# A change to a kernel

A Trainium2 kernel in raw Bass. Each change is traced through the code before it is run; then its result is given, and at the end why.

## The inputs

From the reference program:

~~~python
kernel_name = 'mk_dlrm_tower_d1_rec_r8_18ee69'
~~~

The reference program's inputs, by name, type and shape:

~~~text
dense_ctx: float32 [1024, 16]
ids: int32 [1024, 39]
tbl_0: float32 [12500, 16]
tbl_1: float32 [1250, 16]
tbl_2: float32 [12500, 16]
tbl_3: float32 [12500, 16]
tbl_4: float32 [12500, 16]
tbl_5: float32 [125000, 16]
tbl_6: float32 [1250, 16]
tbl_7: float32 [1250, 16]
tbl_8: float32 [1000, 16]
tbl_9: float32 [1000, 16]
tbl_10: float32 [12500, 16]
tbl_11: float32 [1250, 16]
tbl_12: float32 [1250, 16]
tbl_13: float32 [12500, 16]
tbl_14: float32 [12500, 16]
tbl_15: float32 [12500, 16]
tbl_16: float32 [12500, 16]
tbl_17: float32 [125000, 16]
tbl_18: float32 [125000, 16]
tbl_19: float32 [1000, 16]
tbl_20: float32 [1000, 16]
tbl_21: float32 [1250, 16]
tbl_22: float32 [1000, 16]
tbl_23: float32 [1000, 16]
tbl_24: float32 [12500, 16]
tbl_25: float32 [12500, 16]
tbl_26: float32 [125000, 16]
tbl_27: float32 [1250, 16]
tbl_28: float32 [12500, 16]
tbl_29: float32 [1250, 16]
tbl_30: float32 [1250, 16]
tbl_31: float32 [1250, 16]
tbl_32: float32 [125000, 16]
tbl_33: float32 [125000, 16]
tbl_34: float32 [12500, 16]
tbl_35: float32 [12500, 16]
tbl_36: float32 [125000, 16]
tbl_37: float32 [125000, 16]
tbl_38: float32 [12500, 16]
W_top1: float32 [400, 512]
b_top1: float32 [512]
W_top2: float32 [512, 256]
b_top2: float32 [256]
W_top3: float32 [256, 1]
L0_rec_f0: float32 [1521, 128]
L0_rec_f1: float32 [4992, 128]
L0_rec_f2: float32 [4992, 128]
~~~

## The kernel

This version passes the check below. Parts that the changes do not touch are left out, as marked.

~~~python
import concourse.bass as bass
from concourse import mybir
from contextlib import ExitStack
F32 = mybir.dt.float32
F32R = mybir.dt.float32r
I32 = mybir.dt.int32
ALU = mybir.AluOpType
ACT = mybir.ActivationFunctionType
AX = mybir.AxisListType
BATCH = 1024
FIELDS = 39
DIM = 16
CROSS = 128
DENSE = 16
HID1 = 512
HID2 = 256
DENSE3 = 64 + DENSE
TILE_B = 128
TILES = BATCH // TILE_B
TILE_COLS = TILE_B * DIM
GROUP_COLS = 512
GROUPS = TILE_COLS // GROUP_COLS
ROWS = 128
SLOTS = TILE_COLS // ROWS
SLOTS_G = SLOTS // GROUPS
SLOT_B = ROWS // DIM
SHIFTS = (FIELDS + 1) // 2
PER_CHUNK = 3
CHUNKS = -(-SHIFTS // PER_CHUNK)
PAIR_ROWS = PER_CHUNK * FIELDS
TURNED_ROWS = PAIR_ROWS + CHUNKS - 1
PLACES = CHUNKS + 1
SHIFT_DMAS = PER_CHUNK + CHUNKS
UNITS = -(-FIELDS // 4)
RING = 5
VECTOR_UNITS = (2, 5, 8)
SCALAR_UNITS = tuple(u for u in range(UNITS) if u not in VECTOR_UNITS)
ORDER = (*range(1, CHUNKS), 0)
BY_VECTOR = 11
PRODUCTS_IN_PHASE = ((0, 1), (2, 3), (4, 5), (6,))
FIRST_LAYER_AT = ({1: 0, 4: 1, 7: 2}, {3: 3, 7: 4}, {2: 5, 5: 6}, {})
# ... lines 42 to 46 left out
TURN_EMB_AT = ((6, 7), (7, 1), (7, 4), (7, 8))
COPY_X0T_AT = ((6, 9), (7, 1), (7, 6), (7, 9))
REPEAT_AT = 6
GATHER_FROM = 9
GATHERS = 3
GRAM_AT = {i: ((i + 2) % SLOTS, 3) for i in range(SLOTS)} | {1: (4, 4), 2: (4, 8)}
COPY_GRAM_AT = {i: ((i + 2) % SLOTS, 6) for i in range(SLOTS)} | {0: (4, 1), 1: (4, 6), 2: (4, 9)}
THIRD_LAYER_FROM = (1, 8)
COPY_S3_AT = (3, 4)
X2_RING = 4
SPREAD_RING = 4
PAIRS = (FIELDS + 1) // 2
EMPTY_PLACE = FIELDS
HEAD = (SLOTS - GATHER_FROM) * GATHERS
def unit_fields(u):
    return 4 * u, min(4 * u + 4, FIELDS)
def chunk_rows(k):
    return len(range(k, SHIFTS, CHUNKS)) * FIELDS
def cin_tower(nc, ids, tables, ident, block_mask, w0a, w0b, w1, w2, dense_t, wt1, wt1d, bt1, wt2, bt2, wt3, out):
    with ExitStack() as ctx:
        def sb(name, shape, dt=F32):
            return ctx.enter_context(nc.sbuf_tensor(name, shape, dt))
        def bank(name):
            return ctx.enter_context(nc.psum_tensor(name, [128, 512], F32))
        def sem(name):
            return ctx.enter_context(nc.semaphore(name))
        eye = sb("eye", [128, 128])
        mask = sb("mask", [128, SLOT_B])
        W0 = sb("W0", [PAIR_ROWS, CHUNKS, CROSS])
# ... lines 76 to 81 left out
        idx = sb("idx", [128, FIELDS], I32)
        emb = sb("emb", [128, TURNED_ROWS * DIM])
        x0T = sb("x0T", [128, TILE_COLS])
# ... lines 85 to 91 left out
        S = sb("S", [128, 3, BATCH])
        with nc.sbuf_tensor("shifted", [128, 2, PLACES, GROUP_COLS], F32) as shifted:
# ... lines 94 to 100 left out
        dense3_raw = x0T[0:DENSE3, 0:BATCH].rearrange("p (h c) -> p h c", h=2)
        WT1d3_raw = sb("WT1d3_raw", [DENSE3, HID1])
        WT1_raw = emb[:, 0:3 * HID1].rearrange("p (c n) -> p c n", c=3)
        WT2_raw = x0T[:, BATCH:2 * BATCH].rearrange("p (c n) -> p c n", c=2)
# ... lines 105 to 114 left out
        SPLITS = ([(S[:, c, 0:512], Sh[0][:, c, :], Sl[0][:, c, :], every) for c in range(3)]
# ... lines 116 to 120 left out
        SPLIT_HIGH_AT = {11: (0, 1), 12: (2, 3), 13: (4, 5, 6), 14: (7, 8), 15: (9, 10)}
        SPLIT_LOW_AT = ((12, 3), (12, 4), (13, 3), (13, 4), (14, 2), (14, 3), (14, 4), (15, 2))
        w0_a = shifted[0:PAIR_ROWS, 0, 0:CHUNKS, 0:CROSS]
        w0_b = shifted[0:PAIR_ROWS, 1, 0:CHUNKS, 0:CROSS]
        ring = [bank(f"ring{i}") for i in range(RING)]
        x1_ps = bank("x1_ps")
        misc_ps = bank("misc_ps")
        gram_ps = bank("gram_ps")
        weights_in = sem("weights_in")
# ... lines 130 to 133 left out
        w0_summed = sem("w0_summed")
        ones_set = sem("ones_set")
        empty_set = sem("empty_set")
        idx_in = sem("idx_in")
        gathered = sem("gathered")
        emb_copied = sem("emb_copied")
        emb_turned = sem("emb_turned")
        x0T_copied = sem("x0T_copied")
        shifted_in = [sem("shifted_in0"), sem("shifted_in1")]
        x0r_turned = sem("x0r_turned")
        x0r_copied = sem("x0r_copied")
        first_products = sem("first_products")
        products_made = sem("products_made")
# ... lines 147 to 171 left out
        NS = len(SCALAR_UNITS)
        NV = len(VECTOR_UNITS)
# ... lines 174 to 177 left out
        def group_in(t, g):
            return shifted_in[g % 2], (t * (GROUPS // 2) + g // 2 + 1) * SHIFT_DMAS * 16
        def scaled_before(u, slot):
# ... lines 181 to 183 left out
        E = FIELDS * DIM
        copies = ((emb[:, E:2 * E], emb[:, 0:E]), (emb[:, 2 * E:3 * E], emb[:, 0:E]),
                  (emb[:, 3 * E:TURNED_ROWS * DIM], emb[:, 0:TURNED_ROWS * DIM - 3 * E]))
        def copy_x0T_round(r, bank):
            return (x0T[0:TURNED_ROWS, :].rearrange("f (b d) -> f d b", d=DIM)[:, 4 * r:4 * r + 4, :],
                    bank[0:TURNED_ROWS, :].rearrange("f (d b) -> f d b", d=4))
        def tiles(eng, body):
            body(0, True, 2)
            with eng.Fori(1, TILES - 2) as t:
                body(t, False, 2)
            body(TILES - 2, False, 1)
            body(TILES - 1, False, 0)
        block = ctx.enter_context(nc.Block())
        @block.sync
        def _(sp):
            sp.dma_start(eye[:], ident).then_inc(weights_in, 16)
            sp.dma_start(mask[:], block_mask).then_inc(weights_in, 16)
            sp.dma_start(w0_a, w0a).then_inc(weights_in, 16)
            sp.dma_start(w0_b, w0b).then_inc(weights_in, 16)
            sp.dma_start(W2[:], w1).then_inc(w1_in, 16)
            def shift_group(t, g):
                n = t * GROUPS + g
                p = g % 2
                if g == 0:
                    if isinstance(t, int) and t == 0:
                        sp.wait_ge(w0_summed, 1)
                    sp.wait_ge(x0T_copied, (t + 1) * 4)
                if not (isinstance(n, int) and n < 2):
                    sp.wait_ge(pairs_used, (n - 1) * CHUNKS)
                    sp.wait_ge(x0r_turned, n - 1)
                cols = slice(g * GROUP_COLS, (g + 1) * GROUP_COLS)
                for i in range(PER_CHUNK):
                    start = -CHUNKS * i % FIELDS
                    sp.dma_start(shifted[i * FIELDS:(i + 1) * FIELDS, p, 0, :], x0T[start:start + FIELDS, cols]
                                 ).then_inc(shifted_in[p], 16)
                for o, k in enumerate(ORDER):
                    sp.dma_start(shifted[0:chunk_rows(k), p, o + 1, :], x0T[k:k + chunk_rows(k), cols]
                                 ).then_inc(shifted_in[p], 16)
            def body(t, first, left):
                for g in range(GROUPS):
                    shift_group(t, g)
                    if first and g == 1:
                        sp.wait_ge(w1_low, 1)
                        sp.dma_start(W2[:], w2).then_inc(w1_in, 16)
            tiles(sp, body)
            sp.wait_ge(pairs_used, TILES * GROUPS * CHUNKS)
            sp.wait_ge(x0r_turned, TILES * GROUPS)
            for dst, src in ((WT1_raw, wt1), (WT1d3_raw[:], wt1d), (dense3_raw, dense_t), (WT2_raw, wt2),
                             (BT1[:], bt1), (BT2[:], bt2), (WT3[:], wt3)):
                sp.dma_start(dst, src).then_inc(tower_in, 16)
            sp.wait_ge(y_copied, 1)
            sp.dma_start(out, y).then_inc(y_out, 16)
            sp.wait_ge(y_out, 16)
        @block.gpsimd
        def _(pool):
            def load_idx(t):
                if not isinstance(t, int) or t > 0:
                    pool.wait_ge(gathered, t * FIELDS * 16)
                pool.dma_start(idx[:], ids[:, bass.ds(t, 1), :].rearrange("p t f -> p (t f)")
                               if not isinstance(t, int) else ids[:, t, :]).then_inc(idx_in, 16)
            def idx_loaded(t):
                pool.wait_ge(idx_in, (t + 1) * 16)
            def rows_gathered(t):
                pool.wait_ge(gathered, (t + 1) * FIELDS * 16)
            def gather(t, fields):
                for f in fields:
                    pool.indirect_dma_start(
                        emb[:, f * DIM:(f + 1) * DIM], None, tables[f],
                        bass.IndirectOffsetOnAxis(ap=idx[:, f:f + 1], axis=0)).then_inc(gathered, 16)
            def make_products(t, g, numbers):
                n = t * GROUPS + g
                for o in numbers:
                    if isinstance(n, int) and n * CHUNKS + o < BY_VECTOR:
                        continue
                    if o == 0 or isinstance(n, int) and n * CHUNKS + o == BY_VECTOR:
                        pool.wait_ge(*group_in(t, g))
                    rows = chunk_rows(ORDER[o])
                    pool.tensor_tensor(shifted[0:rows, g % 2, o + 1, :], shifted[0:rows, g % 2, 0, :],
                                       shifted[0:rows, g % 2, o + 1, :], ALU.mult).then_inc(products_made, 1)
            def repeat(c):
                pool.tensor_copy(*copies[c]).then_inc(emb_copied, 1)
            def make_spread(t, i):
                slot = t * SLOTS + i
                g, j = divmod(i, SLOTS_G)
                if j == 0:
                    pool.wait_ge(x0r_copied, t * GROUPS + g + 1)
                if not isinstance(slot, int) or slot >= SPREAD_RING:
                    pool.wait_ge(gram_made, slot - SPREAD_RING + 1)
                pool.tensor_tensor(
                    spread[:, i % SPREAD_RING, :, :],
                    x0r[:, g % 2, j, :].unsqueeze(2).to_broadcast([128, FIELDS + 1, SLOT_B]),
                    mask[:].unsqueeze(1).to_broadcast([128, FIELDS + 1, SLOT_B]),
                    ALU.mult).then_inc(spread_made, 1)
            def split_high(numbers):
                for n in numbers:
                    if n == 0:
                        pool.wait_ge(pairs_used, TILES * GROUPS * CHUNKS)
                        pool.wait_ge(x0r_turned, TILES * GROUPS)
                        pool.wait_ge(x1_low, 2 * TILES * GROUPS)
                        pool.wait_ge(s3_copied, TILES)
                    elif n == 3:
                        pool.wait_ge(tower_in, 7 * 16)
                    whole, high = SPLITS[n][0:2]
                    pool.tensor_copy(high, whole).then_inc(tower_high, 1)
            load_idx(0)
            idx_loaded(0)
            gather(0, range(FIELDS - 4))
            pool.memset(x0r[:, :, :, FIELDS:FIELDS + 1], 1.0).then_inc(ones_set, 1)
            pool.memset(scaled[:, :, EMPTY_PLACE // 2, :, EMPTY_PLACE % 2], 0.0).then_inc(empty_set, 1)
            gather(0, range(FIELDS - 4, FIELDS))
            pool.wait_ge(emb_turned, 4)
            load_idx(1)
            idx_loaded(1)
            gather(1, range(HEAD))
            pool.wait_ge(weights_in, 64)
            pool.wait_ge(ones_set, 1)
            def body(t, first, left):
                for i in range(SLOTS):
                    behind, phase = divmod(i + 6, GROUPS)
                    if behind < GROUPS or left:
                        make_products(t + behind // GROUPS, behind % GROUPS, PRODUCTS_IN_PHASE[phase])
                    if i < REPEAT_AT and left:
                        gather(t + 1, range(HEAD + GATHERS * i, HEAD + GATHERS * (i + 1)))
                    if i == REPEAT_AT and left:
                        rows_gathered(t + 1)
                    if i == GATHER_FROM and left > 1:
                        idx_loaded(t + 2)
                        pool.wait_ge(emb_turned, (t + 2) * 4)
                    make_spread(t, i)
                    if i == REPEAT_AT and left:
                        for c in range(len(copies)):
                            repeat(c)
                        if left > 1:
                            load_idx(t + 2)
                    if i >= GATHER_FROM and left > 1:
                        gather(t + 2, range(GATHERS * (i - GATHER_FROM), GATHERS * (i - GATHER_FROM + 1)))
                    if not left:
                        split_high(SPLIT_HIGH_AT.get(i, ()))
            tiles(pool, body)
        @block.scalar
        def _(act):
            act.wait_ge(w1_in, 16)
            nc.scalar.activation(W1h[:], W2[:].rearrange("p f m -> p (f m)"), ACT.Copy).then_inc(w1_high, 1)
            def copy_x0T(t, rounds=range(4)):
                for r in rounds:
                    act.wait_ge(emb_turned, t * 4 + r + 1)
                    if r == 0:
                        act.wait_ge(shifted_in[0], t * (GROUPS // 2) * SHIFT_DMAS * 16)
                        act.wait_ge(shifted_in[1], t * (GROUPS // 2) * SHIFT_DMAS * 16)
                    nc.scalar.activation(*copy_x0T_round(r, misc_ps), ACT.Copy).then_inc(x0T_copied, 1)
            def copy_x0r(t, g):
                n = t * GROUPS + g
                act.wait_ge(x0r_turned, n + 1)
                if isinstance(n, int) and n < 2:
                    act.wait_ge(ones_set, 1)
                else:
                    act.wait_ge(vector_scaled, (n - 1) * SLOTS_G * NV)
                    act.wait_ge(spread_made, (n - 1) * SLOTS_G)
                nc.scalar.activation(x0r[:, g % 2, :, 0:FIELDS],
                                     misc_ps[:, 0:SLOTS_G * FIELDS].rearrange("p (j f) -> p j f", f=FIELDS),
                                     ACT.Copy).then_inc(x0r_copied, 1)
# ... lines 345 to 361 left out
            def copy_gram(t, i):
                slot = t * SLOTS + i
                act.wait_ge(gram_made, slot + 1)
                if i == 0 and not (isinstance(t, int) and t == 0):
                    act.wait_ge(s3_copied, 2 * t)
                nc.scalar.activation(gram[:, :, i * SLOT_B:(i + 1) * SLOT_B],
                                     gram_ps[:, 0:(FIELDS + 1) * SLOT_B].rearrange("p (f b) -> p f b", b=SLOT_B),
                                     ACT.Copy).then_inc(gram_copied, 1)
            act.wait_ge(gathered, FIELDS * 16)
            for c in (1, 2):
                nc.scalar.activation(*copies[c], ACT.Copy).then_inc(emb_copied, 1)
            for r in (0, 2):
                act.wait_ge(emb_turned, r + 1)
                nc.scalar.activation(*copy_x0T_round(r, ring[r]), ACT.Copy).then_inc(x0T_copied, 1)
            copy_x0r(0, 0)
            high_x1(0, 0)
            def body(t, first, left):
                for i in range(SLOTS):
                    g, j = divmod(i, SLOTS_G)
                    if j == 0:
                        act.wait_ge(x0r_copied, t * GROUPS + g + 1)
                    if not (first and i < 2):
                        act.wait_ge(x2_summed, (t * SLOTS + i - 1) * 2)
                    for u in SCALAR_UNITS:
                        scale_unit(t, i, u)
                        for slot, place in COPY_GRAM_AT.items():
                            if place == (i, u) and slot + 2 < SLOTS:
                                copy_gram(t, slot)
                            elif place == (i, u) and not first:
                                copy_gram(t - 1, slot)
                        for r, place in enumerate(COPY_X0T_AT):
                            if place == (i, u) and left:
                                copy_x0T(t + 1, [r])
                        for gn in range(GROUPS):
                            if gn == 0 and not left:
                                continue
                            tn = t if gn else t + 1
                            if COPY_X0R_AT[gn] == (i, u):
                                copy_x0r(tn, gn)
                        if HIGH_X1_AT == (j, u) and (g + 1 < GROUPS or left):
                            high_x1(t + (g + 1) // GROUPS, (g + 1) % GROUPS)
# ... lines 403 to 434 left out
        def _(dve):
            dve.wait_ge(weights_in, 64)
            nc.vector.tensor_tensor(W0[:], w0_a, w0_b, ALU.add).then_inc(w0_summed, 1)
            dve.wait_ge(w1_high, 1)
            nc.vector.tensor_tensor(W1l[:], W2[:].rearrange("p f m -> p (f m)"), W1h[:].bitcast(F32),
                                    ALU.subtract).then_inc(w1_low, 1)
            def make_products(g, numbers):
                for o in numbers:
                    if o == 0:
                        dve.wait_ge(*group_in(0, g))
                    rows = chunk_rows(ORDER[o])
                    nc.vector.tensor_tensor(shifted[0:rows, g, o + 1, :], shifted[0:rows, g, 0, :],
                                            shifted[0:rows, g, o + 1, :], ALU.mult).then_inc(first_products, 1)
            def low_x1(t, g):
                n = t * GROUPS + g
                dve.wait_ge(pairs_used, (n + 1) * CHUNKS)
                dve.wait_ge(x1_high, n + 1)
                nc.vector.tensor_tensor(x1l[:, g % 2, :], x1_ps[:], x1h[:, g % 2, :].bitcast(F32),
                                        ALU.subtract).then_inc(x1_low, 1)
# ... lines 454 to 491 left out
            def copy_s3(t):
                dve.wait_ge(s3_made, t + 1)
                cols = bass.ds(t * TILE_B, TILE_B)
                nc.vector.tensor_copy(S[:, 2, cols], misc_ps[:, 0:TILE_B]).then_inc(s3_copied, 1)
                nc.vector.tensor_copy(S[:, 1, cols], gram[:, FIELDS, :]).then_inc(s3_copied, 1)
            dve.wait_ge(gathered, FIELDS * 16)
            nc.vector.tensor_copy(*copies[0]).then_inc(emb_copied, 1)
            for r in (1, 3):
                dve.wait_ge(emb_turned, r + 1)
                nc.vector.tensor_copy(*copy_x0T_round(r, ring[r])).then_inc(x0T_copied, 1)
            make_products(0, range(CHUNKS))
            make_products(1, range(BY_VECTOR - CHUNKS))
            low_x1(0, 0)
            sum_x1(0, 0)
            def body(t, first, left):
                for i in range(SLOTS):
                    g, j = divmod(i, SLOTS_G)
                    if j == 0:
                        dve.wait_ge(x0r_copied, t * GROUPS + g + 1)
                    before = not (first and i == 0)
                    tb, ib = (t, i - 1) if i else (t - 1, SLOTS - 1)
                    for step in range(5):
                        if step in (0, 2, 4):
                            scale_unit(t, i, VECTOR_UNITS[step // 2])
                        elif before:
                            sum_x2(tb, ib, step // 2)
                        if (i, step) == COPY_S3_AT and not first:
                            copy_s3(t - 1)
                        if g + 1 < GROUPS or left:
                            if LOW_X1_AT == (j, step):
                                low_x1(t + (g + 1) // GROUPS, (g + 1) % GROUPS)
                            if SUM_X1_AT == (j, step):
                                sum_x1(t + (g + 1) // GROUPS, (g + 1) % GROUPS)
                        if not left and (i, step) in SPLIT_LOW_AT:
                            split_low(SPLIT_LOW_AT.index((i, step)))
# ... lines 527 to 553 left out
        def _(pe):
            def turn_emb(t, rounds=range(4)):
                by_dim = emb[:].rearrange("p (f d) -> p d f", d=DIM)
                for r in rounds:
                    if r == 0:
                        pe.wait_ge(emb_copied, (t + 1) * len(copies))
                    if isinstance(t, int) and t == 0:
                        bank = ring[r]
                    else:
                        bank = misc_ps
                        if r == 0:
                            pe.wait_ge(x0r_copied, t * GROUPS - 1)
                        else:
                            pe.wait_ge(x0T_copied, t * 4 + r)
                    for q in range(4):
                        mm = nc.tensor.transpose(bank[0:TURNED_ROWS, q * TILE_B:(q + 1) * TILE_B],
                                                 by_dim[:, 4 * r + q, :], eye[:])
                    mm.then_inc(emb_turned, 1)
            def ready_x0r(t, g):
                n = t * GROUPS + g
                pe.wait_ge(*group_in(t, g))
                if not (isinstance(n, int) and n == 0):
                    pe.wait_ge(x0r_copied, n)
                if g == 2 and not (isinstance(t, int) and t == 0):
                    pe.wait_ge(s3_copied, 2 * t)
                if g == 3 and not (isinstance(t, int) and t == TILES - 1):
                    pe.wait_ge(x0T_copied, (t + 2) * 4)
            def turn_x0r(g):
                for j in range(SLOTS_G):
                    mm = nc.tensor.transpose(misc_ps[:, j * FIELDS:(j + 1) * FIELDS],
                                             shifted[0:FIELDS, g % 2, 0, j * ROWS:(j + 1) * ROWS],
                                             eye[0:FIELDS, 0:FIELDS])
                mm.then_inc(x0r_turned, 1)
            def first_layer(t, g, o):
                n = t * GROUPS + g
                if o == 0 and not (isinstance(n, int) and n == 0):
                    pe.wait_ge(x1_low, 2 * n)
                rows = slice(0, chunk_rows(ORDER[o]))
                pe.wait_ge(*product_made(n, o))
                nc.tensor.matmul(x1_ps[:], W0[rows, o, :], shifted[rows, g % 2, o + 1, :],
                                 start=(o == 0), stop=(o == CHUNKS - 1)).then_inc(pairs_used, 1)
            def unit(t, i, u):
                slot = t * SLOTS + i
# ... lines 597 to 612 left out
            def gram_slot(t, i):
                slot = t * SLOTS + i
                pe.wait_ge(x2_summed, 2 * (slot + 1))
                pe.wait_ge(spread_made, slot + 1)
                if not isinstance(slot, int) or slot > 0:
                    pe.wait_ge(gram_copied, slot)
                nc.tensor.matmul(gram_ps[:, 0:(FIELDS + 1) * SLOT_B], x2[:, i % X2_RING, :],
                                 spread[:, i % SPREAD_RING, :, :].rearrange("p f b -> p (f b)"),
                                 start=True, stop=True).then_inc(gram_made, 1)
            def third_layer(t, fields):
# ... lines 623 to 633 left out
                if fields[-1] == FIELDS - 1:
                    mm.then_inc(s3_made, 1)
            def keep_warm(n):
                for _ in range(n):
                    nc.tensor.transpose(ring[4][:, 0:128], eye[:], eye[:])
            pe.wait_ge(weights_in, 64)
            pe.wait_ge(ones_set, 1)
            keep_warm(32)
            turn_emb(0)
            keep_warm(64)
            ready_x0r(0, 0)
            turn_x0r(0)
            pe.wait_ge(w0_summed, 1)
            for o in range(CHUNKS):
                first_layer(0, 0, o)
            def body(t, first, left):
                for i in range(SLOTS):
                    if first and i == 0:
                        pe.wait_ge(w1_low, 1)
                    for u in range(UNITS):
                        for gn in range(GROUPS):
                            if TURN_X0R_AT[gn] == (i, u) and (gn or left):
                                ready_x0r(t if gn else t + 1, gn)
                        unit(t, i, u)
                        for slot, place in GRAM_AT.items():
                            if place == (i, u) and slot + 2 < SLOTS:
                                gram_slot(t, slot)
                            elif place == (i, u) and not first:
                                gram_slot(t - 1, slot)
                        for r, place in enumerate(TURN_EMB_AT):
                            if place == (i, u) and left:
                                turn_emb(t + 1, [r])
                        for gn in range(GROUPS):
                            if TURN_X0R_AT[gn] == (i, u) and (gn or left):
                                turn_x0r(gn)
                        g, j = divmod(i, SLOTS_G)
                        if u in FIRST_LAYER_AT[j] and (g + 1 < GROUPS or left):
                            first_layer(t + (g + 1) // GROUPS, (g + 1) % GROUPS, FIRST_LAYER_AT[j][u])
                        f = 2 * (i * UNITS + u - THIRD_LAYER_FROM[0] * UNITS - THIRD_LAYER_FROM[1])
                        if not first and 0 <= f < FIELDS:
                            third_layer(t - 1, range(f, min(f + 2, FIELDS)))
            tiles(pe, body)
            def three_passes(dst, wh, wl, xh, xl, start, stop):
                nc.tensor.matmul(dst, wh, xh, start=start, stop=False)
                nc.tensor.matmul(dst, wl, xh, start=False, stop=False)
# ... lines 679 to 724 left out
def kernel(**inputs):
# ... lines 726 to 731 left out
    w0 = np.zeros((2, PER_CHUNK, FIELDS, CHUNKS, CROSS), f0.dtype)
# ... lines 733 to 739 left out
    w0 = w0.reshape(2, PAIR_ROWS, CHUNKS, CROSS)[:, :, list(ORDER), :]
    def thrice(x):
        t = np.zeros((DENSE3, x.shape[1]), x.dtype)
        t[0:DENSE] = t[32:32 + DENSE] = t[64:64 + DENSE] = x
        return t
    def by_partition(x, width):
        return x.reshape(-1, 128, width).transpose(1, 0, 2)
    arrays = {
        "ids": a["ids"].reshape(TILES, TILE_B, FIELDS).transpose(1, 0, 2),
# ... lines 749 to 761 left out
    arrays |= {f"tbl_{f}": a[f"tbl_{f}"] for f in range(FIELDS)}
    arrays = {f"in_{k}": np.ascontiguousarray(v) for k, v in arrays.items()}
    nc = bacc.Bacc("TRN2", target_bir_lowering=False, num_devices=1)
    aps = {k[3:]: nc.dram_tensor(k, v.shape, mybir.dt.from_np(v.dtype), kind="ExternalInput").ap()
           for k, v in arrays.items()}
    tables = [aps.pop(f"tbl_{f}") for f in range(FIELDS)]
    out = nc.dram_tensor("out_y", (128, TILES), F32, kind="ExternalOutput").ap()
    cin_tower(nc, tables=tables, out=out, **aps)
# ... lines 770 to 772 left out
~~~

## The check

Each version is built for the chip and then run in the instruction-level simulator with its race detector on. The run must end, and the outputs must be finite and agree with the reference within bounds. A version can fail by a data race, a semaphore race, a deadlock, NaN or inf, wrong values, a read of memory that it has not written, or a refusal by the build. The simulator fills memory that was never written with NaN and refuses most reads of bytes that still belong to an earlier tile.

## Change 1, to the kernel above

~~~diff
--- before.py
+++ after.py
@@ -28,27 +28,29 @@
 PER_CHUNK = 3
 CHUNKS = -(-SHIFTS // PER_CHUNK)
 PAIR_ROWS = PER_CHUNK * FIELDS
-TURNED_ROWS = PAIR_ROWS + CHUNKS - 1
 PLACES = CHUNKS + 1
-SHIFT_DMAS = PER_CHUNK + CHUNKS
+SHIFT_DMAS = PER_CHUNK + 3
 UNITS = -(-FIELDS // 4)
 RING = 5
 VECTOR_UNITS = (2, 5, 8)
 SCALAR_UNITS = tuple(u for u in range(UNITS) if u not in VECTOR_UNITS)
-ORDER = (*range(1, CHUNKS), 0)
-BY_VECTOR = 11
+BY_VECTOR = CHUNKS
+LANES = 4
+TAKES = -(-FIELDS // LANES)
+GROUP_B = GROUP_COLS // DIM
+LAST_LANES = (FIELDS - (TAKES - 1) * LANES) * GROUP_B
+STORED_ROWS = FIELDS * PER_CHUNK + 2 * LANES
+STORES = PER_CHUNK + 2
+AHEAD = 3
+TAKES_IN_PHASE = ((0, 1, 2), (3, 4, 5), (6, 7), (8, 9))
 PRODUCTS_IN_PHASE = ((0, 1), (2, 3), (4, 5), (6,))
+FIRST_LAYER_AT_FIRST = {1: {4: 0, 7: 1}, 2: {0: 2, 2: 3, 4: 4, 6: 5, 8: 6}}
 FIRST_LAYER_AT = ({1: 0, 4: 1, 7: 2}, {3: 3, 7: 4}, {2: 5, 5: 6}, {})
 HIGH_X1_AT = (2, 9)
 LOW_X1_AT = (3, 0)
 SUM_X1_AT = (3, 2)
 TURN_X0R_AT = {1: (0, 5), 2: (4, 5), 3: (8, 5), 0: (12, 5)}
 COPY_X0R_AT = {1: (0, 6), 2: (4, 6), 3: (8, 6), 0: (12, 6)}
-TURN_EMB_AT = ((6, 7), (7, 1), (7, 4), (7, 8))
-COPY_X0T_AT = ((6, 9), (7, 1), (7, 6), (7, 9))
-REPEAT_AT = 6
-GATHER_FROM = 9
-GATHERS = 3
 GRAM_AT = {i: ((i + 2) % SLOTS, 3) for i in range(SLOTS)} | {1: (4, 4), 2: (4, 8)}
 COPY_GRAM_AT = {i: ((i + 2) % SLOTS, 6) for i in range(SLOTS)} | {0: (4, 1), 1: (4, 6), 2: (4, 9)}
 THIRD_LAYER_FROM = (1, 8)
@@ -57,12 +59,11 @@
 SPREAD_RING = 4
 PAIRS = (FIELDS + 1) // 2
 EMPTY_PLACE = FIELDS
-HEAD = (SLOTS - GATHER_FROM) * GATHERS
 def unit_fields(u):
     return 4 * u, min(4 * u + 4, FIELDS)
 def chunk_rows(k):
     return len(range(k, SHIFTS, CHUNKS)) * FIELDS
-def cin_tower(nc, ids, tables, ident, block_mask, w0a, w0b, w1, w2, dense_t, wt1, wt1d, bt1, wt2, bt2, wt3, out):
+def cin_tower(nc, ids, bases, tables, ident, block_mask, w0a, w0b, w1, w2, dense_t, wt1, wt1d, bt1, wt2, bt2, wt3, out):
     with ExitStack() as ctx:
         def sb(name, shape, dt=F32):
             return ctx.enter_context(nc.sbuf_tensor(name, shape, dt))
@@ -79,9 +80,11 @@
         BT1 = sb("BT1", [128, HID1 // 128])
         BT2 = sb("BT2", [128, HID2 // 128])
         WT3 = sb("WT3", [128, HID2 // 128])
-        idx = sb("idx", [128, FIELDS], I32)
-        emb = sb("emb", [128, TURNED_ROWS * DIM])
-        x0T = sb("x0T", [128, TILE_COLS])
+        all_ids = sb("all_ids", [128, TILES * GROUPS, TAKES], I32)
+        base = sb("base", [128, TAKES], I32)
+        idx = sb("idx", [128, GROUPS, TAKES], I32)
+        emb = sb("emb", [128, 2, TAKES, DIM])
+        rows = nc.dram_tensor("rows", (GROUPS, STORED_ROWS, GROUP_COLS), F32).ap()
         x0r = sb("x0r", [128, 2, SLOTS_G, FIELDS + 1])
         x1h = sb("x1h", [128, 2, GROUP_COLS], F32R)
         x1l = sb("x1l", [128, 2, GROUP_COLS], F32R)
@@ -98,10 +101,10 @@
         WT2l = sb("WT2l", [128, 2, 2 * HID2], F32R)
         dense3 = sb("dense3", [DENSE3, 2, BATCH // 2], F32R)
         WT1d3 = sb("WT1d3", [DENSE3, HID1], F32R)
-        dense3_raw = x0T[0:DENSE3, 0:BATCH].rearrange("p (h c) -> p h c", h=2)
+        dense3_raw = sb("dense3_raw", [DENSE3, 2, BATCH // 2])
         WT1d3_raw = sb("WT1d3_raw", [DENSE3, HID1])
-        WT1_raw = emb[:, 0:3 * HID1].rearrange("p (c n) -> p c n", c=3)
-        WT2_raw = x0T[:, BATCH:2 * BATCH].rearrange("p (c n) -> p c n", c=2)
+        WT1_raw = sb("WT1_raw", [128, 3, HID1])
+        WT2_raw = sb("WT2_raw", [128, 2, 2 * HID2])
         S0h = sb("S0h", [128, 3, BATCH // 2], F32R)
         S0l = sb("S0l", [128, 3, BATCH // 2], F32R)
         Sh = (S0h[:], W1h[:, 0:3 * 512].rearrange("p (c n) -> p c n", c=3))
@@ -135,10 +138,10 @@
         ones_set = sem("ones_set")
         empty_set = sem("empty_set")
         idx_in = sem("idx_in")
+        base_in = sem("base_in")
+        idx_made = sem("idx_made")
+        stored = sem("stored")
         gathered = sem("gathered")
-        emb_copied = sem("emb_copied")
-        emb_turned = sem("emb_turned")
-        x0T_copied = sem("x0T_copied")
         shifted_in = [sem("shifted_in0"), sem("shifted_in1")]
         x0r_turned = sem("x0r_turned")
         x0r_copied = sem("x0r_copied")
@@ -181,46 +184,59 @@
             if u in VECTOR_UNITS:
                 return vector_scaled, slot * NV + VECTOR_UNITS.index(u) + 1
             return scalar_scaled, slot * NS + SCALAR_UNITS.index(u) + 1
-        E = FIELDS * DIM
-        copies = ((emb[:, E:2 * E], emb[:, 0:E]), (emb[:, 2 * E:3 * E], emb[:, 0:E]),
-                  (emb[:, 3 * E:TURNED_ROWS * DIM], emb[:, 0:TURNED_ROWS * DIM - 3 * E]))
-        def copy_x0T_round(r, bank):
-            return (x0T[0:TURNED_ROWS, :].rearrange("f (b d) -> f d b", d=DIM)[:, 4 * r:4 * r + 4, :],
-                    bank[0:TURNED_ROWS, :].rearrange("f (d b) -> f d b", d=4))
         def tiles(eng, body):
-            body(0, True, 2)
-            with eng.Fori(1, TILES - 2) as t:
-                body(t, False, 2)
-            body(TILES - 2, False, 1)
+            body(0, True, 1)
+            with eng.Fori(1, TILES - 1) as t:
+                body(t, False, 1)
             body(TILES - 1, False, 0)
+        def base_dma(eng, g, i):
+            start = -CHUNKS * i % FIELDS
+            eng.dma_start(shifted[i * FIELDS:(i + 1) * FIELDS, g % 2, 0, :], rows[g, start:start + FIELDS, :]
+                          ).then_inc(shifted_in[g % 2], 16)
         block = ctx.enter_context(nc.Block())
         @block.sync
         def _(sp):
+            sp.dma_start(base[:], bases).then_inc(base_in, 16)
+            sp.dma_start(w0_a, w0a).then_inc(weights_in, 16)
+            sp.dma_start(w0_b, w0b).then_inc(weights_in, 16)
             sp.dma_start(eye[:], ident).then_inc(weights_in, 16)
             sp.dma_start(mask[:], block_mask).then_inc(weights_in, 16)
-            sp.dma_start(w0_a, w0a).then_inc(weights_in, 16)
-            sp.dma_start(w0_b, w0b).then_inc(weights_in, 16)
             sp.dma_start(W2[:], w1).then_inc(w1_in, 16)
+            def store_group(t, g):
+                n = t * GROUPS + g
+                sp.wait_ge(gathered, (n + 1) * TAKES * 16)
+                p = g % 2
+                whole = (TAKES - 1) * LANES
+                part = rows[g, 0:PER_CHUNK * FIELDS, :].rearrange("(c f) n -> c f n", c=PER_CHUNK)
+                for c in range(PER_CHUNK):
+                    sp.dma_start(part[c, 0:whole, :].rearrange("(i q) (b d) -> (q b) i d", q=LANES, d=DIM),
+                                 emb[:, p, 0:TAKES - 1, :]).then_inc(stored, 16)
+                sp.dma_start(part[:, whole:FIELDS, :].rearrange("c q (b d) -> (q b) c d", d=DIM),
+                             emb[0:LAST_LANES, p, TAKES - 1:TAKES, :].to_broadcast([LAST_LANES, PER_CHUNK, DIM])
+                             ).then_inc(stored, 16)
+                sp.dma_start(rows[g, PER_CHUNK * FIELDS:STORED_ROWS, :]
+                             .rearrange("(i q) (b d) -> (q b) i d", q=LANES, d=DIM),
+                             emb[:, p, 0:2, :]).then_inc(stored, 16)
             def shift_group(t, g):
                 n = t * GROUPS + g
                 p = g % 2
-                if g == 0:
-                    if isinstance(t, int) and t == 0:
-                        sp.wait_ge(w0_summed, 1)
-                    sp.wait_ge(x0T_copied, (t + 1) * 4)
+                if isinstance(n, int) and n == 0:
+                    sp.wait_ge(w0_summed, 1)
+                sp.wait_ge(stored, (n + 1) * STORES * 16)
                 if not (isinstance(n, int) and n < 2):
                     sp.wait_ge(pairs_used, (n - 1) * CHUNKS)
                     sp.wait_ge(x0r_turned, n - 1)
-                cols = slice(g * GROUP_COLS, (g + 1) * GROUP_COLS)
-                for i in range(PER_CHUNK):
-                    start = -CHUNKS * i % FIELDS
-                    sp.dma_start(shifted[i * FIELDS:(i + 1) * FIELDS, p, 0, :], x0T[start:start + FIELDS, cols]
-                                 ).then_inc(shifted_in[p], 16)
-                for o, k in enumerate(ORDER):
-                    sp.dma_start(shifted[0:chunk_rows(k), p, o + 1, :], x0T[k:k + chunk_rows(k), cols]
+                if not (isinstance(n, int) and n == 0):
+                    for i in range(PER_CHUNK):
+                        base_dma(sp, g, i)
+                for a, b in ((0, 2), (2, 4), (4, CHUNKS)):
+                    sp.dma_start(shifted[0:PAIR_ROWS, p, 1 + a:1 + b, :],
+                                 bass.AP(tensor=rows.tensor, offset=rows[g, a:a + 1, :].offset,
+                                         ap=[[GROUP_COLS, PAIR_ROWS], [GROUP_COLS, b - a], [1, GROUP_COLS]])
                                  ).then_inc(shifted_in[p], 16)
             def body(t, first, left):
                 for g in range(GROUPS):
+                    store_group(t, g)
                     shift_group(t, g)
                     if first and g == 1:
                         sp.wait_ge(w1_low, 1)
@@ -228,7 +244,7 @@
             tiles(sp, body)
             sp.wait_ge(pairs_used, TILES * GROUPS * CHUNKS)
             sp.wait_ge(x0r_turned, TILES * GROUPS)
-            for dst, src in ((WT1_raw, wt1), (WT1d3_raw[:], wt1d), (dense3_raw, dense_t), (WT2_raw, wt2),
+            for dst, src in ((WT1_raw[:], wt1), (WT1d3_raw[:], wt1d), (dense3_raw[:], dense_t), (WT2_raw[:], wt2),
                              (BT1[:], bt1), (BT2[:], bt2), (WT3[:], wt3)):
                 sp.dma_start(dst, src).then_inc(tower_in, 16)
             sp.wait_ge(y_copied, 1)
@@ -236,20 +252,25 @@
             sp.wait_ge(y_out, 16)
         @block.gpsimd
         def _(pool):
-            def load_idx(t):
-                if not isinstance(t, int) or t > 0:
-                    pool.wait_ge(gathered, t * FIELDS * 16)
-                pool.dma_start(idx[:], ids[:, bass.ds(t, 1), :].rearrange("p t f -> p (t f)")
-                               if not isinstance(t, int) else ids[:, t, :]).then_inc(idx_in, 16)
-            def idx_loaded(t):
-                pool.wait_ge(idx_in, (t + 1) * 16)
-            def rows_gathered(t):
-                pool.wait_ge(gathered, (t + 1) * FIELDS * 16)
-            def gather(t, fields):
-                for f in fields:
+            def make_idx(t, g):
+                n = t * GROUPS + g
+                pool.tensor_tensor(idx[:, g, :], all_ids[:, bass.ds(n, 1), :].rearrange("p n i -> p (n i)"),
+                                   base[:], ALU.add).then_inc(idx_made, 1)
+            def idx_free(t, g):
+                n = t * GROUPS + g
+                if not (isinstance(n, int) and n < GROUPS):
+                    pool.wait_ge(gathered, (n - GROUPS + 1) * TAKES * 16)
+            def emb_free(t, g):
+                n = t * GROUPS + g
+                pool.wait_ge(idx_made, n + 1)
+                if not (isinstance(n, int) and n < 2):
+                    pool.wait_ge(stored, (n - 1) * STORES * 16)
+            def gather(g, takes):
+                for i in takes:
+                    lanes = 128 if i < TAKES - 1 else LAST_LANES
                     pool.indirect_dma_start(
-                        emb[:, f * DIM:(f + 1) * DIM], None, tables[f],
-                        bass.IndirectOffsetOnAxis(ap=idx[:, f:f + 1], axis=0)).then_inc(gathered, 16)
+                        emb[0:lanes, g % 2, i, :], None, tables,
+                        bass.IndirectOffsetOnAxis(ap=idx[0:lanes, g, i:i + 1], axis=0)).then_inc(gathered, 16)
             def make_products(t, g, numbers):
                 n = t * GROUPS + g
                 for o in numbers:
@@ -257,11 +278,9 @@
                         continue
                     if o == 0 or isinstance(n, int) and n * CHUNKS + o == BY_VECTOR:
                         pool.wait_ge(*group_in(t, g))
-                    rows = chunk_rows(ORDER[o])
-                    pool.tensor_tensor(shifted[0:rows, g % 2, o + 1, :], shifted[0:rows, g % 2, 0, :],
-                                       shifted[0:rows, g % 2, o + 1, :], ALU.mult).then_inc(products_made, 1)
-            def repeat(c):
-                pool.tensor_copy(*copies[c]).then_inc(emb_copied, 1)
+                    height = chunk_rows(o)
+                    pool.tensor_tensor(shifted[0:height, g % 2, o + 1, :], shifted[0:height, g % 2, 0, :],
+                                       shifted[0:height, g % 2, o + 1, :], ALU.mult).then_inc(products_made, 1)
             def make_spread(t, i):
                 slot = t * SLOTS + i
                 g, j = divmod(i, SLOTS_G)
@@ -285,38 +304,45 @@
                         pool.wait_ge(tower_in, 7 * 16)
                     whole, high = SPLITS[n][0:2]
                     pool.tensor_copy(high, whole).then_inc(tower_high, 1)
-            load_idx(0)
-            idx_loaded(0)
-            gather(0, range(FIELDS - 4))
+            pool.dma_start(all_ids[:], ids).then_inc(idx_in, 16)
             pool.memset(x0r[:, :, :, FIELDS:FIELDS + 1], 1.0).then_inc(ones_set, 1)
             pool.memset(scaled[:, :, EMPTY_PLACE // 2, :, EMPTY_PLACE % 2], 0.0).then_inc(empty_set, 1)
-            gather(0, range(FIELDS - 4, FIELDS))
-            pool.wait_ge(emb_turned, 4)
-            load_idx(1)
-            idx_loaded(1)
-            gather(1, range(HEAD))
+            pool.wait_ge(base_in, 16)
+            pool.wait_ge(idx_in, 16)
+            for g in range(GROUPS):
+                make_idx(0, g)
+            for g in range(2):
+                emb_free(0, g)
+                gather(g, range(TAKES))
+            make_products(0, 1, range(CHUNKS))
             pool.wait_ge(weights_in, 64)
             pool.wait_ge(ones_set, 1)
             def body(t, first, left):
                 for i in range(SLOTS):
-                    behind, phase = divmod(i + 6, GROUPS)
-                    if behind < GROUPS or left:
-                        make_products(t + behind // GROUPS, behind % GROUPS, PRODUCTS_IN_PHASE[phase])
-                    if i < REPEAT_AT and left:
-                        gather(t + 1, range(HEAD + GATHERS * i, HEAD + GATHERS * (i + 1)))
-                    if i == REPEAT_AT and left:
-                        rows_gathered(t + 1)
-                    if i == GATHER_FROM and left > 1:
-                        idx_loaded(t + 2)
-                        pool.wait_ge(emb_turned, (t + 2) * 4)
+                    g, phase = divmod(i, SLOTS_G)
+                    ahead, ahead_phase = divmod(i + 6, SLOTS_G)
+                    coming = g + AHEAD < GROUPS or left
+                    tc, gc = t + (g + AHEAD) // GROUPS, (g + AHEAD) % GROUPS
+                    start = first and i < SLOTS_G
+                    later = g + AHEAD + 1 < GROUPS or left
+                    tl, gl = t + (g + AHEAD + 1) // GROUPS, (g + AHEAD + 1) % GROUPS
+                    if not start and (ahead < GROUPS or left):
+                        make_products(t + ahead // GROUPS, ahead % GROUPS, PRODUCTS_IN_PHASE[ahead_phase])
+                    if start and phase % 2 == 0:
+                        emb_free(0, 2 + phase // 2)
+                    elif coming and phase == 0:
+                        emb_free(tc, gc)
+                    if phase == 2 and later:
+                        idx_free(tl, gl)
                     make_spread(t, i)
-                    if i == REPEAT_AT and left:
-                        for c in range(len(copies)):
-                            repeat(c)
-                        if left > 1:
-                            load_idx(t + 2)
-                    if i >= GATHER_FROM and left > 1:
-                        gather(t + 2, range(GATHERS * (i - GATHER_FROM), GATHERS * (i - GATHER_FROM + 1)))
+                    if start:
+                        gather(2 + phase // 2, range(5 * (phase % 2), 5 * (phase % 2) + 5))
+                    elif coming:
+                        gather(gc, TAKES_IN_PHASE[phase])
+                    if phase == 2 and later:
+                        make_idx(tl, gl)
+                    if start and phase > 1:
+                        make_products(0, 2, PRODUCTS_IN_PHASE[ahead_phase])
                     if not left:
                         split_high(SPLIT_HIGH_AT.get(i, ()))
             tiles(pool, body)
@@ -324,13 +350,6 @@
         def _(act):
             act.wait_ge(w1_in, 16)
             nc.scalar.activation(W1h[:], W2[:].rearrange("p f m -> p (f m)"), ACT.Copy).then_inc(w1_high, 1)
-            def copy_x0T(t, rounds=range(4)):
-                for r in rounds:
-                    act.wait_ge(emb_turned, t * 4 + r + 1)
-                    if r == 0:
-                        act.wait_ge(shifted_in[0], t * (GROUPS // 2) * SHIFT_DMAS * 16)
-                        act.wait_ge(shifted_in[1], t * (GROUPS // 2) * SHIFT_DMAS * 16)
-                    nc.scalar.activation(*copy_x0T_round(r, misc_ps), ACT.Copy).then_inc(x0T_copied, 1)
             def copy_x0r(t, g):
                 n = t * GROUPS + g
                 act.wait_ge(x0r_turned, n + 1)
@@ -367,12 +386,10 @@
                 nc.scalar.activation(gram[:, :, i * SLOT_B:(i + 1) * SLOT_B],
                                      gram_ps[:, 0:(FIELDS + 1) * SLOT_B].rearrange("p (f b) -> p f b", b=SLOT_B),
                                      ACT.Copy).then_inc(gram_copied, 1)
-            act.wait_ge(gathered, FIELDS * 16)
-            for c in (1, 2):
-                nc.scalar.activation(*copies[c], ACT.Copy).then_inc(emb_copied, 1)
-            for r in (0, 2):
-                act.wait_ge(emb_turned, r + 1)
-                nc.scalar.activation(*copy_x0T_round(r, ring[r]), ACT.Copy).then_inc(x0T_copied, 1)
+            act.wait_ge(w0_summed, 1)
+            act.wait_ge(stored, STORES * 16)
+            for i in range(PER_CHUNK):
+                base_dma(act, 0, i)
             copy_x0r(0, 0)
             high_x1(0, 0)
             def body(t, first, left):
@@ -389,9 +406,6 @@
                                 copy_gram(t, slot)
                             elif place == (i, u) and not first:
                                 copy_gram(t - 1, slot)
-                        for r, place in enumerate(COPY_X0T_AT):
-                            if place == (i, u) and left:
-                                copy_x0T(t + 1, [r])
                         for gn in range(GROUPS):
                             if gn == 0 and not left:
                                 continue
@@ -442,9 +456,9 @@
                 for o in numbers:
                     if o == 0:
                         dve.wait_ge(*group_in(0, g))
-                    rows = chunk_rows(ORDER[o])
-                    nc.vector.tensor_tensor(shifted[0:rows, g, o + 1, :], shifted[0:rows, g, 0, :],
-                                            shifted[0:rows, g, o + 1, :], ALU.mult).then_inc(first_products, 1)
+                    height = chunk_rows(o)
+                    nc.vector.tensor_tensor(shifted[0:height, g, o + 1, :], shifted[0:height, g, 0, :],
+                                            shifted[0:height, g, o + 1, :], ALU.mult).then_inc(first_products, 1)
             def low_x1(t, g):
                 n = t * GROUPS + g
                 dve.wait_ge(pairs_used, (n + 1) * CHUNKS)
@@ -494,13 +508,7 @@
                 cols = bass.ds(t * TILE_B, TILE_B)
                 nc.vector.tensor_copy(S[:, 2, cols], misc_ps[:, 0:TILE_B]).then_inc(s3_copied, 1)
                 nc.vector.tensor_copy(S[:, 1, cols], gram[:, FIELDS, :]).then_inc(s3_copied, 1)
-            dve.wait_ge(gathered, FIELDS * 16)
-            nc.vector.tensor_copy(*copies[0]).then_inc(emb_copied, 1)
-            for r in (1, 3):
-                dve.wait_ge(emb_turned, r + 1)
-                nc.vector.tensor_copy(*copy_x0T_round(r, ring[r])).then_inc(x0T_copied, 1)
             make_products(0, range(CHUNKS))
-            make_products(1, range(BY_VECTOR - CHUNKS))
             low_x1(0, 0)
             sum_x1(0, 0)
             def body(t, first, left):
@@ -552,23 +560,6 @@
             split_hidden1(1)
         @block.tensor
         def _(pe):
-            def turn_emb(t, rounds=range(4)):
-                by_dim = emb[:].rearrange("p (f d) -> p d f", d=DIM)
-                for r in rounds:
-                    if r == 0:
-                        pe.wait_ge(emb_copied, (t + 1) * len(copies))
-                    if isinstance(t, int) and t == 0:
-                        bank = ring[r]
-                    else:
-                        bank = misc_ps
-                        if r == 0:
-                            pe.wait_ge(x0r_copied, t * GROUPS - 1)
-                        else:
-                            pe.wait_ge(x0T_copied, t * 4 + r)
-                    for q in range(4):
-                        mm = nc.tensor.transpose(bank[0:TURNED_ROWS, q * TILE_B:(q + 1) * TILE_B],
-                                                 by_dim[:, 4 * r + q, :], eye[:])
-                    mm.then_inc(emb_turned, 1)
             def ready_x0r(t, g):
                 n = t * GROUPS + g
                 pe.wait_ge(*group_in(t, g))
@@ -576,8 +567,6 @@
                     pe.wait_ge(x0r_copied, n)
                 if g == 2 and not (isinstance(t, int) and t == 0):
                     pe.wait_ge(s3_copied, 2 * t)
-                if g == 3 and not (isinstance(t, int) and t == TILES - 1):
-                    pe.wait_ge(x0T_copied, (t + 2) * 4)
             def turn_x0r(g):
                 for j in range(SLOTS_G):
                     mm = nc.tensor.transpose(misc_ps[:, j * FIELDS:(j + 1) * FIELDS],
@@ -588,9 +577,9 @@
                 n = t * GROUPS + g
                 if o == 0 and not (isinstance(n, int) and n == 0):
                     pe.wait_ge(x1_low, 2 * n)
-                rows = slice(0, chunk_rows(ORDER[o]))
+                used = slice(0, chunk_rows(o))
                 pe.wait_ge(*product_made(n, o))
-                nc.tensor.matmul(x1_ps[:], W0[rows, o, :], shifted[rows, g % 2, o + 1, :],
+                nc.tensor.matmul(x1_ps[:], W0[used, o, :], shifted[used, g % 2, o + 1, :],
                                  start=(o == 0), stop=(o == CHUNKS - 1)).then_inc(pairs_used, 1)
             def unit(t, i, u):
                 slot = t * SLOTS + i
@@ -638,9 +627,7 @@
                     nc.tensor.transpose(ring[4][:, 0:128], eye[:], eye[:])
             pe.wait_ge(weights_in, 64)
             pe.wait_ge(ones_set, 1)
-            keep_warm(32)
-            turn_emb(0)
-            keep_warm(64)
+            keep_warm(128)
             ready_x0r(0, 0)
             turn_x0r(0)
             pe.wait_ge(w0_summed, 1)
@@ -660,15 +647,13 @@
                                 gram_slot(t, slot)
                             elif place == (i, u) and not first:
                                 gram_slot(t - 1, slot)
-                        for r, place in enumerate(TURN_EMB_AT):
-                            if place == (i, u) and left:
-                                turn_emb(t + 1, [r])
                         for gn in range(GROUPS):
                             if TURN_X0R_AT[gn] == (i, u) and (gn or left):
                                 turn_x0r(gn)
                         g, j = divmod(i, SLOTS_G)
-                        if u in FIRST_LAYER_AT[j] and (g + 1 < GROUPS or left):
-                            first_layer(t + (g + 1) // GROUPS, (g + 1) % GROUPS, FIRST_LAYER_AT[j][u])
+                        places = FIRST_LAYER_AT_FIRST.get(i, {}) if first and g == 0 else FIRST_LAYER_AT[j]
+                        if u in places and (g + 1 < GROUPS or left):
+                            first_layer(t + (g + 1) // GROUPS, (g + 1) % GROUPS, places[u])
                         f = 2 * (i * UNITS + u - THIRD_LAYER_FROM[0] * UNITS - THIRD_LAYER_FROM[1])
                         if not first and 0 <= f < FIELDS:
                             third_layer(t - 1, range(f, min(f + 2, FIELDS)))
@@ -737,15 +722,22 @@
                 w0[0, i, :, k] = f0[one, other]
                 if k + i > 0:
                     w0[1, i, :, k] = f0[other, one]
-    w0 = w0.reshape(2, PAIR_ROWS, CHUNKS, CROSS)[:, :, list(ORDER), :]
+    w0 = w0.reshape(2, PAIR_ROWS, CHUNKS, CROSS)
     def thrice(x):
         t = np.zeros((DENSE3, x.shape[1]), x.dtype)
         t[0:DENSE] = t[32:32 + DENSE] = t[64:64 + DENSE] = x
         return t
     def by_partition(x, width):
         return x.reshape(-1, 128, width).transpose(1, 0, 2)
+    ids = np.zeros((TILES * GROUPS, GROUP_B, TAKES * LANES), np.int32)
+    ids[:, :, 0:FIELDS] = a["ids"].reshape(TILES * GROUPS, GROUP_B, FIELDS)
+    ids = ids.reshape(TILES * GROUPS, GROUP_B, TAKES, LANES).transpose(3, 1, 0, 2).reshape(128, TILES * GROUPS, TAKES)
+    starts = np.zeros(TAKES * LANES, np.int32)
+    starts[1:FIELDS] = np.cumsum([a[f"tbl_{f}"].shape[0] for f in range(FIELDS - 1)])
     arrays = {
-        "ids": a["ids"].reshape(TILES, TILE_B, FIELDS).transpose(1, 0, 2),
+        "ids": ids,
+        "bases": np.repeat(starts.reshape(TAKES, LANES).T, GROUP_B, axis=0),
+        "tables": np.concatenate([a[f"tbl_{f}"] for f in range(FIELDS)]),
         "ident": np.eye(128, dtype=np.float32),
         "block_mask": np.kron(np.eye(SLOT_B, dtype=np.float32), np.ones((DIM, 1), np.float32)),
         "w0a": w0[0], "w0b": w0[1],
@@ -759,13 +751,11 @@
         "bt2": a["b_top2"].reshape(-1, 128).T,
         "wt3": a["W_top3"].reshape(-1, 128).T,
     }
-    arrays |= {f"tbl_{f}": a[f"tbl_{f}"] for f in range(FIELDS)}
     arrays = {f"in_{k}": np.ascontiguousarray(v) for k, v in arrays.items()}
     nc = bacc.Bacc("TRN2", target_bir_lowering=False, num_devices=1)
     aps = {k[3:]: nc.dram_tensor(k, v.shape, mybir.dt.from_np(v.dtype), kind="ExternalInput").ap()
            for k, v in arrays.items()}
-    tables = [aps.pop(f"tbl_{f}") for f in range(FIELDS)]
     out = nc.dram_tensor("out_y", (128, TILES), F32, kind="ExternalOutput").ap()
-    cin_tower(nc, tables=tables, out=out, **aps)
+    cin_tower(nc, out=out, **aps)
     r = run_bass_kernel_spmd(nc, [arrays], core_ids=[0])
     return np.ascontiguousarray(r.results[0]["out_y"].T).reshape(BATCH, 1)
~~~

### Trace

1. The diff in order.
- Constants: ORDER, TURNED_ROWS and the transpose/copy places go. SHIFT_DMAS=6, BY_VECTOR=7, LANES=4, TAKES=10, LAST_LANES=96, STORED_ROWS=125, STORES=5 and FIRST_LAYER_AT_FIRST come.
- Buffers: `all_ids`, `base`, `idx[128,4,10]`, `emb[128,2,10,16]`, DRAM `rows[4,125,512]`, and own buffers for `dense3_raw`, `WT1_raw`, `WT2_raw`. `x0T` goes.
- Semaphores: `base_in`, `idx_made`, `stored` come. `emb_copied`, `emb_turned`, `x0T_copied` go.
- Sync: `store_group`, and a new `shift_group` reading DRAM.
- Pool: `make_idx`, `idx_free`, `emb_free`, `gather(g, takes)`, new schedule.
- Act: issues `base_dma(act, 0, i)`; copies to `x0T` go.
- Vector: only group 0's products.
- Tensor: `turn_emb` goes, first-layer places change.
- Host: ids, bases, one joined table, W0 unpermuted.

2. Layout. Partition q*32+b, take i holds field 4i+q. The host `transpose(3, 1, 0, 2)` gives (lane, b, group, take), and `np.repeat(starts.reshape(TAKES, LANES).T, GROUP_B, axis=0)` gives [128,10] alike. `starts[1:FIELDS]` takes 38 cumulative sums for 39 fields. The last take uses 96 lanes, fields 36 to 38. The values line up.

3. Are all `rows` bytes written before they are read? Three stores fill fields 0..35 of each copy, one fills 36..38 of all three, and one fills rows 117..124 with fields 0..7. That is five, matching STORES. In `(q b)` the strides are 512 and 16, and 32*16=512, so they merge to 128 steps of 16. Base starts are 0, 32, 25, ending at row 70. The shifted reads reach row 116+6=122, below 125. Place o+1 holds row r+o, the old order with k=o; W0 is unpermuted to match.

4. Shift counts. Three base DMAs plus three ranges (0,2),(2,4),(4,7) make 6. For n=0 sync issues three and act three, both after `w0_summed` and `stored`>=80, so `w0_a` in `shifted` is already consumed. Group n+2 on the same semaphore is issued only after `pairs_used` covers group n, so `shifted_in` has one group in flight.

5. Can `store_group` n overwrite `rows[g]` while group n-4's loads still read it? Sync first passed `shift_group(n-1)`, which waited `pairs_used` >= (n-2)*7, covering groups up to n-3. Their products waited `group_in`. For n=4 the value is 14, groups 0 and 1. Group 0's reads are closed.

6. `stored`: sync waits (n+1)*80 before the next group's stores are issued. Every increment counted belongs to group n or earlier. `emb_free(n)` waits (n-1)*80, so group n-2, the previous user of that half, has been stored.

7. `gathered` needs the same test. `store_group(t, g)` has `sp.wait_ge(gathered, (n + 1) * TAKES * 16)`, 160 for group 0. Pool runs:
`for g in range(2): emb_free(0, g); gather(g, range(TAKES))`.
For g=1, `emb_free` waits only `idx_made` >= 2; the `stored` wait is skipped for n<2. Twenty gathers, 320 increments, are therefore in flight on one semaphore while sync waits for 160. Can group 1's increments meet that wait? The Trainium skill's DMA page says a DMA's 16 engines post their +1 independently, that a wait for 16·(k+1) with two DMAs in flight on one semaphore can pass before DMA k landed, and asks for one semaphore per in-flight slot. An engine with work left in group 0 can be covered by faster engines already in group 1. Nothing printed excludes that.

8. Middle trip: `emb_free(n)` waits only for group n-2's store. Group n-1's gathers may still be running when group n's are issued, and sync then waits n*160 for group n-1. The same ambiguity recurs. `idx_free` waits (n-3)*160. It is ordered more strongly by the earlier `emb_free` only through the same doubtful count: `stored` proves that a store ran, and that store was admitted by `gathered`. Last trip: group 31's wait is 5120, the full total, which is unambiguous.
Before the change, `gather(t+2)` came only after `emb_turned` >= (t+2)*4, behind the full count of tile t+1, so each `gathered` wait was whole. That protection left with the removed lines.

9. Deadlock at the start. Pool gathers 0 and 1, then `make_products(0, 1, range(CHUNKS))` waits `shifted_in[1]` >= 96. Sync reaches `shift_group(1)` with no `pairs_used` wait. At i=2 pool waits `shifted_in[0]` >= 192; sync needs `pairs_used` >= 7 and `x0r_turned` >= 1, both from the tensor prologue. At i=6 group 3 needs `pairs_used` >= 14. First-layer steps at i=1 and i=2 (u=4,7 and 0,2,4,6,8) supply it from products already made. Act's `high_x1` at (2,9) follows (2,8). No cycle appears in the printed part.

10. Steady progress. In group n, phase 0, pool issues group n+3 after `stored` (n+2)*80. Indices for n+4 are made at phase 2, before phase 0 of group n+1 uses them. At t=7 only g=0 issues a gather, group 31, whose idx was made at t=6, g=3. The Fori covers t=1..6, and n reaches 31.

11. Legality and space. The pool integer add reads SBUF only. `to_broadcast` repeats a source, which the skill allows. Per partition, 7872+8192+156=16220 bytes go and 1280+40+160+1280+4096+6144+4096=17096 come, +876; the total cannot be formed. The raw buffers load after all `pairs_used` and `x0r_turned`, so sharing bytes with `shifted` is safe. `misc_ps` loses the `x0T` rounds together with their waits; `x0r_copied` n and `s3_copied` 2t remain.

12. `product_made`, `unit`, `third_layer` and the other omitted bodies are not judged.

13. Weighing. Data layout, DRAM reuse, `shifted` and progress all close. What stays open is `gathered`: its partial waits can be met by increments of a later group's gathers, first at sync's wait for 160. Any stale `emb` read would come only after that wait. Whether the detector treats gathers of one pool queue as ordered is the remaining doubt. The forecast is a semaphore race on `gathered`.

Verdict before the run: it fails with a semaphore race (chance of passing: 36 in 100).

### Result

The version failed with a semaphore race.

~~~text
SemaphoreRace: SP (I-59) waits for semaphore $112 gathered >= 160, which can be met by Pool (I-319) (incremented it to 16), Pool (I-322) (incremented it to 32), Pool (I-325) (incremented it to 48), Pool (I-328) (incremented it to 64), Pool (I-331) (incremented it to 80), Pool (I-334) (incremented it to 96), Pool (I-337) (incremented it to 112), Pool (I-340) (incremented it to 128), Pool (I-343) (incremented it to 144), Pool (I-346) (incremented it to 160) and also by Pool (I-350) (incremented it to 176), Pool (I-353) (incremented it to 192), Pool (I-356) (incremented it to 208), Pool (I-359) (incremented it to 224), Pool (I-362) (incremented it to 240), Pool (I-365) (incremented it to 256), Pool (I-368) (incremented it to 272), Pool (I-371) (incremented it to 288), Pool (I-374) (incremented it to 304), Pool (I-377) (incremented it to 320): on hardware the wait may pass after either.
~~~

## Trying a fix

Step 7 found this fault: SP's wait for `gathered` >= 160 can be met by group 0's ten gathers (16 to 160) or group 1's (176 to 320). Step 8 names the later trips. One semaphore per `emb` half makes every count whole, in `store_group` and `idx_free` alike.

~~~diff
--- before.py
+++ after.py
@@ -142,5 +142,5 @@
         idx_made = sem("idx_made")
         stored = sem("stored")
-        gathered = sem("gathered")
+        gathered = [sem("gathered0"), sem("gathered1")]
         shifted_in = [sem("shifted_in0"), sem("shifted_in1")]
         x0r_turned = sem("x0r_turned")
@@ -181,4 +181,6 @@
         def group_in(t, g):
             return shifted_in[g % 2], (t * (GROUPS // 2) + g // 2 + 1) * SHIFT_DMAS * 16
+        def group_gathered(t, g):
+            return gathered[g % 2], (t * (GROUPS // 2) + g // 2 + 1) * TAKES * 16
         def scaled_before(u, slot):
             if u in VECTOR_UNITS:
@@ -205,5 +207,5 @@
             def store_group(t, g):
                 n = t * GROUPS + g
-                sp.wait_ge(gathered, (n + 1) * TAKES * 16)
+                sp.wait_ge(*group_gathered(t, g))
                 p = g % 2
                 whole = (TAKES - 1) * LANES
@@ -260,5 +262,5 @@
                 n = t * GROUPS + g
                 if not (isinstance(n, int) and n < GROUPS):
-                    pool.wait_ge(gathered, (n - GROUPS + 1) * TAKES * 16)
+                    pool.wait_ge(*group_gathered(t - 1, g))
             def emb_free(t, g):
                 n = t * GROUPS + g
@@ -271,5 +273,5 @@
                     pool.indirect_dma_start(
                         emb[0:lanes, g % 2, i, :], None, tables,
-                        bass.IndirectOffsetOnAxis(ap=idx[0:lanes, g, i:i + 1], axis=0)).then_inc(gathered, 16)
+                        bass.IndirectOffsetOnAxis(ap=idx[0:lanes, g, i:i + 1], axis=0)).then_inc(gathered[g % 2], 16)
             def make_products(t, g, numbers):
                 n = t * GROUPS + g
~~~

Group n+2 reuses a semaphore only after `emb_free` has seen group n's stores, which follow SP's full wait for group n. Its increments are therefore ordered after those counted, also for `idx_free`. Each half reaches 160 per group, and `t - 1` names the group four earlier. One semaphore is added and no byte of SBUF. A left-out user of `gathered`, or a fault hidden behind this first wait, is the remaining risk; a pass is likely. Chance of passing: 79 in 100.

The patched version passed the check.

The run confirms that two semaphores, one per `emb` half, close the race, and no fault hidden behind it appeared. The patch cures the fault: each wait now counts only its own half's gathers, and groups n and n+1 may still overlap. It gives up nothing but one semaphore. A full `gathered` wait in `emb_free` would also serve, at the price of that overlap. The patched version was not run on a chip.

## Why change 1 failed

The deciding rule is in the Trainium skill's DMA page: a DMA's 16 engines finish independently, so a later DMA's increments can fill an earlier count, and each in-flight slot needs its own semaphore. Before the change, tile t+2's gathers stood behind `emb_turned`, which followed the full count of tile t+1.

On a chip, `store_group` could copy `emb` rows that have not landed into `rows`. The skill reports stale reads of this kind on trn2; harm in this kernel is not run.

The trace in hindsight. Step 7 decided it and holds: it names the wait and the totals that the message prints. Step 8 holds too, and found what had protected the old kernel. The result settles the doubt left in step 13: the checker does not treat the increments of group 0's and group 1's gathers as ordered for this wait, though they are on one pool queue. The patched version's pass supports, in the simulator, the closings of steps 3, 5, 9 and 11 on layout, DRAM reuse, progress and space, and covers the bodies that step 12 left unjudged.

To carry over. When a change lets a second buffer's gathers start before the first buffer's count has been waited for, list for each wait on that semaphore the increments that it does not count. Such an increment is safe if it is ordered after the wait, or after all the increments that the wait counts; it races only if it is ordered after neither. Where one races, either give each in-flight buffer its own semaphore and hold the buffer's reuse behind its full count, or hold the second buffer's gathers behind the first buffer's full count. In the patched version `idx_free` may wait for group n while group n+2's gathers already raise the same semaphore; that is safe, because they were issued after group n's full count.
